# A change to a kernel

A Trainium2 kernel in Tile for eight cores. Each change is traced through the code before it is run; then its result is given, and at the end why.

## The inputs

From the reference program:

~~~python
kernel_name = 'mk_conv_preact_d1_conv_nchw768_a461b6'
_drawn_inputs = setup_float32
def setup_float32(seed: int = 0):
    np.random.seed(seed)
    _w = jnp.asarray
    def _rec_inputs():
        import jax
        import jax.numpy as jnp
        _gk = jax.random.key(0)
        x = -0.0001538 + 1 * jax.random.normal(jax.random.fold_in(_gk, 1), (8, 768, 32, 32), jnp.float32)
        return x
    x = _rec_inputs()
    def _L0_conv_setup():
        import jax, jax.numpy as jnp
        import numpy as np
        HEADS = 12
        key = jax.random.key(0)
        ks = jax.random.split(key, 5)
        B, C, H, W = (8, 768, 32, 32)
        s = 1.0 / np.sqrt(C)
        x = jax.random.normal(ks[0], (B, C, H, W), dtype=jnp.float32)
        Wq = jax.random.normal(ks[1], (C, C), dtype=jnp.float32) * s
        Wk = jax.random.normal(ks[2], (C, C), dtype=jnp.float32) * s
        Wv = jax.random.normal(ks[3], (C, C), dtype=jnp.float32) * s
        Wp = jax.random.normal(ks[4], (C, C), dtype=jnp.float32) * s
        return {'x': x, 'Wq': Wq, 'Wk': Wk, 'Wv': Wv, 'Wp': Wp}
    _L0_conv_all = _L0_conv_setup()
    _L0_conv_in = {k: v for k, v in _L0_conv_all.items() if k in ('Wq', 'Wk', 'Wv', 'Wp', )}
    del _L0_conv_all
    return {
        "x": x,
        "L0_conv_Wq": _L0_conv_in["Wq"],
        "L0_conv_Wk": _L0_conv_in["Wk"],
        "L0_conv_Wv": _L0_conv_in["Wv"],
        "L0_conv_Wp": _L0_conv_in["Wp"],
    }
def setup_float32(seed=0):
    import zlib
    import numpy as np
    out = dict(_drawn_inputs(seed))
    spreads = {}
    factors = {}
    for name, (base, spread) in spreads.items():
        noise = np.random.default_rng([zlib.crc32(name.encode()), seed]).standard_normal(out[name].shape)
        drawn = base * np.exp(spread * noise) if base else spread * noise
        out[name] = jnp.asarray(drawn.astype(out[name].dtype))
    for name, factor in factors.items():
        out[name] = (out[name] * factor).astype(out[name].dtype)
    return out
def setup_inputs():
    return {k: jnp.asarray(v).astype(jnp.bfloat16) for k, v in setup_float32(0).items()}
~~~

## The kernel

This version passes the check below.

~~~python
import ml_dtypes
import numpy as np
import concourse.bass as bass
import concourse.tile as tile
from concourse import mybir
from concourse.kernels.custom_comms.operand import get_peer_info
from concourse.libnrt import PhysicalAddress
from concourse.replica_groups import logical_to_physical_core_id
BF = mybir.dt.bfloat16
F32 = mybir.dt.float32
AF = mybir.ActivationFunctionType
ALU = mybir.AluOpType
ENG = mybir.EngineType
CHUNKS = [(0, 768), (768, 256)]
JP = 1
def input_shard_spec():
    return {"x": (("core_a", "core_b", "hbm"), None, None, None)}
def kernel(tc, ins, outs):
    nc = tc.nc
    xd = ins["x"].rearrange("o (p j) h w -> p (o j) (h w)", j=6)
    outd = outs[0].rearrange("b (p j) h w -> p b j (h w)", j=6)
    wd = {k: ins["L0_conv_W" + k] for k in "qkvp"}
    ident_d = nc.inline_tensor(np.eye(128).astype(ml_dtypes.bfloat16), name="ident_c")
    grp = np.kron(np.eye(32), np.full((4, 4), 1.0 / 24)).astype(np.float32)
    grp_d = nc.inline_tensor(grp, name="grp_c")
    from contextlib import ExitStack
    es = ExitStack()
    pers = es.enter_context(tc.sbuf_pool(name="pers", bufs=1))
    psS = es.enter_context(tc.psum_pool(name="psS", bufs=2))
    psV = es.enter_context(tc.psum_pool(name="psV", bufs=1))
    psM = es.enter_context(tc.psum_pool(name="psM", bufs=2))
    ptp = es.enter_context(tc.sbuf_pool(name="ptp", bufs=6))
    atp = es.enter_context(tc.sbuf_pool(name="atp", bufs=3))
    early = ExitStack()
    ep = early.enter_context(tc.sbuf_pool(name="early", bufs=1))
    x = pers.tile([128, 6, 1024], BF, name="x")
    ident = pers.tile([128, 128], BF, name="ident")
    G = pers.tile([128, 128], F32, name="G")
    kT = pers.tile([128, 6, 1024], BF, name="kT")
    qT = pers.tile([128, 6, 1024], BF, name="qT")
    V = pers.tile([128, 8, 12, 65], BF, name="V")
    aT = pers.tile([128, 6, 1024], BF, name="aT")
    WpT = pers.tile([128, 6, 768], BF, name="WpT")
    xn = ep.tile([128, 6, 1024], BF, name="xn")
    WT = {k: ep.tile([128, 6, 768], BF, name="WT" + k) for k in "qkv"}
    Wn = {k: ep.tile([128, 24, 192], BF, name="Wn" + k) for k in "kqvp"}
    def load_w(k, c0, c1, eng):
        for P in range(4):
            if k == "p":
                src = wd[k].rearrange("(C k) (ci P i) -> P k C ci i", k=32, P=4, i=32)[P]
                for ci in range(6):
                    eng.dma_start(out=Wn[k][32 * P : 32 * P + 32, c0:c1, 32 * ci : 32 * ci + 32], in_=src[:, c0:c1, ci, :])
            else:
                src = wd[k].rearrange("(C k) (P e) -> P k C e", k=32, P=4)[P]
                eng.dma_start(out=Wn[k][32 * P : 32 * P + 32, c0:c1, :], in_=src[:, c0:c1, :])
    Wf = {k: ep.tile([128, 768], BF, name="Wf" + k) for k in "kq"}
    nc.sync.dma_start(out=ident[:], in_=ident_d[:, :])
    for j in range(6):
        nc.sync.dma_start(out=x[:, j, :], in_=xd[:, j, :])
    for k in "kq":
        nc.sync.dma_start(out=Wf[k][:], in_=wd[k][0:128, :])
    nc.sync.dma_start(out=G[:], in_=grp_d[:, :])
    load_w("v", 0, 12, nc.sync)
    load_w("k", 4, 24, nc.sync)
    load_w("q", 4, 24, nc.sync)
    load_w("v", 12, 24, nc.sync)
    load_w("p", 0, 24, nc.sync)
    nc.gpsimd.memset(V[:, :, :, 64:65], 1.0)
    epst = pers.tile([128, 1], F32, name="epst")
    nc.gpsimd.memset(epst[:], 1e-5)
    warm = pers.tile([128, 1], F32, name="warm")
    nc.scalar.activation(warm[:], epst[:], AF.Sqrt)
    def wt_unit(k, t):
        def go():
            if k == "p":
                src = Wn[k][:, 4 * t : 4 * t + 4, :].rearrange("p C (j i) -> p j C i", j=6)
                dst = WpT
            else:
                src = Wn[k][:, 4 * t : 4 * t + 4, :].rearrange("p C (i j) -> p j C i", j=6)
                dst = WT[k]
            for j in range(6):
                nc.vector.transpose(dst[:, j, 128 * t : 128 * t + 128], src[:, j])
        return go
    DT, AT = (0, 2, 4, 5), (1, 3)
    st = pers.tile([128, 8, 6], F32, name="st")
    sa = pers.tile([128, 4], F32, name="sa")
    junk = ep.tile([128, 1024], BF, name="junk")
    for i, j in enumerate(DT):
        for h in range(2):
            nc.vector.bn_stats(st[:, 2 * i + h, :], x[:, j, 512 * h : 512 * h + 512])
    for i, j in enumerate(AT):
        nc.scalar.activation(junk[:], x[:, j, :], AF.Copy, accum_out=sa[:, i : i + 1])
        nc.scalar.activation(junk[:], x[:, j, :], AF.Square, accum_out=sa[:, 2 + i : 3 + i])
    for k in "kq":
        pm = psM.tile([128, 6, 128], BF, name="mt")
        for j in range(6):
            nc.tensor.transpose(pm[:, j, :], Wf[k][:, j:768:6], ident[:])
        nc.scalar.activation(WT[k][:, :, 0:128], pm[:], AF.Copy)
    sb = pers.tile([128, 2], F32, name="sb")
    nc.vector.tensor_reduce(sb[:], sa[:].rearrange("p (s i) -> p s i", i=2), axis=mybir.AxisListType.X, op=ALU.add)
    nc.vector.tensor_scalar(sb[:], sb[:], 1.0 / 1024, None, op0=ALU.mult)
    mv = pers.tile([128, 2], F32, name="mv")
    nc.vector.bn_aggr(mv[:], st[:])
    m2 = pers.tile([128, 2], F32, name="m2")
    nc.vector.scalar_tensor_tensor(mv[:, 1:2], mv[:, 0:1], mv[:, 0:1], mv[:, 1:2], op0=ALU.mult, op1=ALU.add)
    nc.vector.scalar_tensor_tensor(m2[:], mv[:], 4.0, sb[:], op0=ALU.mult, op1=ALU.add)
    gps = psV.tile([128, 2], F32, name="pv0")
    nc.tensor.matmul(gps[:], G[:], m2[:], start=True, stop=True)
    gs = pers.tile([128, 2], F32, name="gs")
    nc.vector.tensor_copy(gs[:], gps[:])
    nvar = pers.tile([128, 1], F32, name="nvar")
    nc.vector.scalar_tensor_tensor(nvar[:], gs[:, 0:1], gs[:, 0:1], gs[:, 1:2], op0=ALU.mult, op1=ALU.subtract)
    sd = pers.tile([128, 1], F32, name="sd")
    nc.scalar.activation(sd[:], nvar[:], AF.Sqrt, bias=epst[:], scale=-1.0)
    rstd = pers.tile([128, 1], F32, name="rstd")
    nc.vector.reciprocal(rstd[:], sd[:])
    nmr = pers.tile([128, 1], F32, name="nmr")
    nc.vector.scalar_tensor_tensor(nmr[:], gs[:, 0:1], -1.0, rstd[:], op0=ALU.mult, op1=ALU.mult)
    for j in range(6):
        if j in (2, 5):
            nc.scalar.activation(xn[:, j, :], x[:, j, :], AF.Identity, bias=nmr[:], scale=rstd[:])
        else:
            nc.vector.tensor_scalar(xn[:, j, :], x[:, j, :], gs[:, 0:1], rstd[:], op0=ALU.subtract, op1=ALU.mult)
    nc.scalar.activation(warm[:], epst[:], AF.Exp)
    def qk_unit(k, dst, pair, n0, w):
        def go():
            pm = psM.tile([128, w], F32, name="mt")
            for j in range(6):
                nc.tensor.matmul(pm[:], WT[k][:, j, pair * 128 : pair * 128 + 128], xn[:, j, n0 : n0 + w], start=j == 0, stop=j == 5)
            nc.vector.tensor_copy(dst[:, pair, n0 : n0 + w], pm[:])
        return go
    def v_unit(half, mt):
        def go():
            pm = psM.tile([128, 6, 64], F32, name="mt")
            for j in range(6):
                nc.tensor.matmul(pm[:], xn[:, j, mt * 128 : mt * 128 + 128], WT["v"][:, j, half * 384 : half * 384 + 384], start=j == 0, stop=j == 5)
            nc.vector.tensor_copy(V[:, mt, half * 6 : half * 6 + 6, 0:64], pm[:])
        return go
    macros = []
    for c, (n0, w) in enumerate(CHUNKS):
        nbs = w // 128
        for pair in range(6):
            blocks = [(mt, nb) for mt in range(8) for nb in range(nbs)]
            slots = [blocks[i : i + 4] for i in range(0, len(blocks), 4)]
            for i in range(0, len(slots), 2):
                macros.append((c, pair, slots[i : i + 2], i == 0, i + 2 >= len(slots)))
    first = {}
    last = {}
    fmt = {}
    for i, (c, pair, sl, _, _) in enumerate(macros):
        for q in sl:
            for mt, nb in q:
                fmt.setdefault((c, pair, mt), i)
    for i, (c, pair, _, _, _) in enumerate(macros):
        first.setdefault((c, pair), i)
        last[(c, pair)] = i
    fillers = []
    def add(dl, ea, cost, fn):
        fillers.append((dl, len(fillers), ea, cost, fn))
    for t in range(3):
        add(0.05, 0, 0, wt_unit("v", t))
    for t in range(3, 6):
        add(first[(0, 3)] - 3, 0, 0, wt_unit("v", t))
    for t in range(1, 6):
        add(first[(0, t)] - 2, 0, 0, wt_unit("k", t))
        add(first[(0, t)] - 2, 0, 0, wt_unit("q", t))
    for mt in range(8):
        add(fmt[(0, 0, mt)] + 1, 0, 1180, v_unit(0, mt))
    for mt in range(8):
        add(fmt[(0, 3, mt)] + 1, 0, 1180, v_unit(1, mt))
    for pair in range(6):
        f = first[(0, pair)]
        if pair:
            add(f, 0, 1580, qk_unit("k", kT, pair, 0, 512))
            add(f, 0, 1580, qk_unit("q", qT, pair, 0, 512))
            add(f, 0, 1580, qk_unit("q", qT, pair, 512, 512))
        add(fmt[(0, pair, 4)], 0, 1580, qk_unit("k", kT, pair, 512, 512))
    fillers = fillers
    late = []
    attn = {}
    def tr_unit(c, pair):
        n0, w = CHUNKS[c]
        nbs = w // 128
        def go():
            pm = psM.tile([128, w], BF, name="mt")
            for nb in range(nbs):
                nc.tensor.transpose(pm[:, nb * 128 : nb * 128 + 128], attn[(c, pair)][:, nb, :], ident[:])
            nc.vector.tensor_copy(aT[:, pair, n0 : n0 + w], pm[:])
        return go
    for c, (n0, w) in enumerate(CHUNKS):
        for pair in range(6):
            e = last[(c, pair)] + 2
            add(e + 0.5, e, 66 * w / 128, tr_unit(c, pair))
    for t in range(6):
        add(first[(1, 0)] - 14 + 2 * t, 12, 0, wt_unit("p", t))
    state = {}
    def S_mms(k):
        c, pair, slots, _, _ = macros[k]
        n0, w = CHUNKS[c]
        for si, sl in enumerate(slots):
            sp = psS.tile([128, 2, 512], F32, name="S")
            runs = []
            for i, (mt, nb) in enumerate(sl):
                if runs and runs[-1][0] == mt:
                    runs[-1][3] += 1
                else:
                    runs.append([mt, nb, i, 1])
            for mt, nb, i, cnt in runs:
                for h in range(2):
                    r = slice(64 * h, 64 * h + 64)
                    nc.tensor.matmul(
                        sp[:, h, i * 128 : (i + cnt) * 128],
                        kT[r, pair, mt * 128 : mt * 128 + 128],
                        qT[r, pair, n0 + nb * 128 : n0 + (nb + cnt) * 128],
                        start=True, stop=True,
                    )
            pt = ptp.tile([128, 2, 512], BF, name="PT")
            nc.scalar.activation(pt[:], sp[:], AF.Exp, scale=0.125)
            state[(k, si)] = pt
    pvt = {}
    def PV_mms(k):
        c, pair, slots, isf, isl = macros[k]
        n0, w = CHUNKS[c]
        nbs = w // 128
        if isf:
            pvt[0] = psV.tile([128, nbs, 65], F32, name="pv0")
            pvt[1] = psV.tile([128, nbs, 65], F32, name="pv1")
        for si, sl in enumerate(slots):
            pt = state.pop((k, si))
            for i, (mt, nb) in enumerate(sl):
                for h in range(2):
                    nc.tensor.matmul(
                        pvt[h][:, nb, :],
                        pt[:, h, i * 128 : i * 128 + 128],
                        V[:, mt, 2 * pair + h, :],
                        start=(mt == 0 and nb == 0), stop=(mt == 7 and nb == nbs - 1),
                        skip_group_check=True,
                    )
        if isl:
            at = atp.tile([128, nbs, 128], BF, name="attn")
            for h in range(2):
                rc = atp.tile([128, nbs, 1], F32, name="rc%d" % h)
                nc.vector.reciprocal(rc[:], pvt[h][:, :, 64:65])
                nc.vector.tensor_tensor(at[:, :, 64 * h : 64 * h + 64], pvt[h][:, :, 0:64], rc[:].to_broadcast([128, nbs, 64]), op=ALU.mult)
            attn[(c, pair)] = at
    def run_fillers(k, force=False):
        pass
    opened = {}
    def proj_unit(c, j, n0, w, ot, jj, off):
        def go():
            pm = psM.tile([128, w], F32, name="mt")
            for ci in range(6):
                nc.tensor.matmul(pm[:], WpT[:, ci, j : 768 : 6], aT[:, ci, n0 : n0 + w], start=ci == 0, stop=ci == 5)
            nc.vector.tensor_tensor(ot[:, jj, off : off + w], pm[:], x[:, j, n0 : n0 + w], op=ALU.add)
        return go
    ms = tc.manual_schedule(engines={ENG.PE, ENG.Activation})
    ms.__enter__()
    pk = psM.tile([128, 512], F32, name="mt")
    pq = psM.tile([128, 512], F32, name="mt")
    for j in (0, 1, 2, 3, 4, 5):
        nc.tensor.matmul(pk[:], WT["k"][:, j, 0:128], xn[:, j, 0:512], start=j == 0, stop=j == 5)
        nc.tensor.matmul(pq[:], WT["q"][:, j, 0:128], xn[:, j, 0:512], start=j == 0, stop=j == 5)
    nc.vector.tensor_copy(kT[:, 0, 0:512], pk[:])
    nc.scalar.activation(qT[:, 0, 0:512], pq[:], AF.Copy)
    qk_unit("q", qT, 0, 512, 512)()
    NM = len(macros)
    order = sorted(fillers)
    total = sum(f[3] for f in order)
    nph1 = first[(1, 0)]
    done_cost = 0.0
    def pump(k, lim, budget):
        used = 0.0
        while order:
            f = None
            for g in order:
                if g[2] <= k:
                    f = g
                    break
            if f is None:
                break
            if f[0] > lim and used >= budget:
                break
            order.remove(f)
            f[4]()
            used += f[3]
        return used
    ph1_cost = sum(f[3] for f in order if f[0] < nph1 + 1)
    for k in range(nph1):
        if k > 0:
            pass
        S_mms(k)
        if k > 0:
            PV_mms(k - 1)
        rem = sum(f[3] for f in order if f[0] < nph1)
        pump(k, k + 1, rem / (nph1 - k))
    pump(nph1, nph1, 0)
    early.close()
    lp = es.enter_context(tc.sbuf_pool(name="late", bufs=1))
    otp = es.enter_context(tc.sbuf_pool(name="otp", bufs=1))
    pieces = []
    for c, (n0, w) in enumerate(CHUNKS):
        for j0 in range(0, 6, JP):
            rv = lp.tile([128, 7, JP * w], BF, name="rv_%d_%d" % (c, j0))
            ot = otp.tile([128, JP, w], BF, name="ot_%d_%d" % (c, j0))
            pieces.append((c, j0, rv, ot))
    def add_proj(c):
        n0, w = CHUNKS[c]
        e = last[(c, 5)] + 2
        for c2, j0, rv, ot in pieces:
            if c2 != c:
                continue
            for jj in range(JP):
                for o in range(0, w, 512):
                    ww = min(512, w - o)
                    order.append((NM + 1, 10000 + len(order), e, 6 * ww * 0.513, proj_unit(c, j0 + jj, n0 + o, ww, ot, jj, o)))
    add_proj(0)
    order.sort()
    for k in range(nph1, NM):
        S_mms(k)
        PV_mms(k - 1)
        rem = sum(f[3] for f in order if f[2] < NM)
        pump(k, k + 1, rem / (NM - k))
    PV_mms(NM - 1)
    pump(NM + 10, NM + 10, 0)
    add_proj(1)
    pump(NM + 10, NM + 10, 0)
    ms.__exit__(None, None, None)
    with tc.collective(replica_groups=[list(range(8))], shared_outs=[p[2][:] for p in pieces], sems=len(pieces)) as cc:
        for arm in tc.SwitchCoreId([ENG.Pool, ENG.SP], n=128):
            r = arm.logical % 8
            base = arm.logical - r
            pas = [PhysicalAddress.from_phys(logical_to_physical_core_id(base + i, arm.node_id_4), node_id=arm.node_id_4) for i in range(8)]
            if r == 0:
                cc.wait_entry_barrier(synchronizes=[p[2][:] for p in pieces])
                infos = [get_peer_info(pas[i], pas[0]) for i in range(1, 8)]
                tot = sum(bin(i.peer_dma_mask).count("1") for i in infos)
                for i, (c, j0, rv, ot) in enumerate(pieces):
                    n0, w = CHUNKS[c]
                    for jj in range(JP):
                        nc.sync.dma_start(out=outd[:, 0, j0 + jj, n0 : n0 + w], in_=ot[:, jj, :])
                    cc.wait_inc(cc.sems[i], tot, acquire=[rv[:]])
                    for jj in range(JP):
                        nc.sync.dma_start(out=outd[:, 1:8, j0 + jj, n0 : n0 + w], in_=rv[:, :, jj * w : (jj + 1) * w])
            else:
                pi = get_peer_info(pas[r], pas[0])
                for i, (c, j0, rv, ot) in enumerate(pieces):
                    cc.remote_dma(rv[:, r - 1, :], ot[:].rearrange("p j n -> p (j n)"), remote_sem=cc.sems[i], pid=pi.peer_pid, routing_id=pi.peer_routing_id, dma_engine_mask=pi.peer_dma_mask)
    es.close()
~~~

## The check

Each version is built for the chip and then run in the instruction-level simulator with its race detector on. The run must end, and the outputs must be finite and agree with the reference within bounds. A version can fail by a data race, a semaphore race, a deadlock, NaN or inf, wrong values, a read of memory that it has not written, or a refusal by the build. The simulator fills memory that was never written with NaN and refuses most reads of bytes that still belong to an earlier tile. Tile gives a tile its slot at its first write; tiles of one tag take their slots in the order in which the code first writes them, while other ready work may be reordered; a deadlock over slots is found when the kernel is built.

## Change 1, to the kernel above

~~~diff
--- before.py
+++ after.py
@@ -1,18 +1,21 @@
+from contextlib import ExitStack
 import ml_dtypes
 import numpy as np
 import concourse.bass as bass
 import concourse.tile as tile
-from concourse import mybir
+from concourse import bass_isa, mybir
 from concourse.kernels.custom_comms.operand import get_peer_info
 from concourse.libnrt import PhysicalAddress
 from concourse.replica_groups import logical_to_physical_core_id
 BF = mybir.dt.bfloat16
 F32 = mybir.dt.float32
+I32 = mybir.dt.int32
 AF = mybir.ActivationFunctionType
 ALU = mybir.AluOpType
+AX = mybir.AxisListType
 ENG = mybir.EngineType
-CHUNKS = [(0, 768), (768, 256)]
-JP = 1
+CHUNKS = [(0, 512), (512, 256), (768, 256)]
+SAFE = 1120.0
 def input_shard_spec():
     return {"x": (("core_a", "core_b", "hbm"), None, None, None)}
 def kernel(tc, ins, outs):
@@ -23,14 +26,14 @@
     ident_d = nc.inline_tensor(np.eye(128).astype(ml_dtypes.bfloat16), name="ident_c")
     grp = np.kron(np.eye(32), np.full((4, 4), 1.0 / 24)).astype(np.float32)
     grp_d = nc.inline_tensor(grp, name="grp_c")
-    from contextlib import ExitStack
     es = ExitStack()
     pers = es.enter_context(tc.sbuf_pool(name="pers", bufs=1))
     psS = es.enter_context(tc.psum_pool(name="psS", bufs=2))
     psV = es.enter_context(tc.psum_pool(name="psV", bufs=1))
     psM = es.enter_context(tc.psum_pool(name="psM", bufs=2))
     ptp = es.enter_context(tc.sbuf_pool(name="ptp", bufs=6))
-    atp = es.enter_context(tc.sbuf_pool(name="atp", bufs=3))
+    atp = es.enter_context(tc.sbuf_pool(name="atp", bufs=8))
+    smp = es.enter_context(tc.sbuf_pool(name="smp", bufs=2))
     early = ExitStack()
     ep = early.enter_context(tc.sbuf_pool(name="early", bufs=1))
     x = pers.tile([128, 6, 1024], BF, name="x")
@@ -41,35 +44,49 @@
     V = pers.tile([128, 8, 12, 65], BF, name="V")
     aT = pers.tile([128, 6, 1024], BF, name="aT")
     WpT = pers.tile([128, 6, 768], BF, name="WpT")
-    xn = ep.tile([128, 6, 1024], BF, name="xn")
-    WT = {k: ep.tile([128, 6, 768], BF, name="WT" + k) for k in "qkv"}
+    xn = pers.tile([128, 6, 1024], BF, name="xn")
+    WT = {"q": pers.tile([128, 6, 768], BF, name="WTq")}
+    for k in "kv":
+        WT[k] = ep.tile([128, 6, 768], BF, name="WT" + k)
     Wn = {k: ep.tile([128, 24, 192], BF, name="Wn" + k) for k in "kqvp"}
-    def load_w(k, c0, c1, eng):
+    ok = pers.tile([128, 3, 6], F32, name="ok")
+    okc = pers.tile([128, 3], F32, name="okc")
+    flag = {c: pers.tile([128, 1], I32, name="flag%d" % c) for c in (0, 1)}
+    kn = pers.tile([128, 6], F32, name="kn")
+    def load_w(k, c0, c1):
         for P in range(4):
             if k == "p":
                 src = wd[k].rearrange("(C k) (ci P i) -> P k C ci i", k=32, P=4, i=32)[P]
                 for ci in range(6):
-                    eng.dma_start(out=Wn[k][32 * P : 32 * P + 32, c0:c1, 32 * ci : 32 * ci + 32], in_=src[:, c0:c1, ci, :])
+                    nc.sync.dma_start(out=Wn[k][32 * P : 32 * P + 32, c0:c1, 32 * ci : 32 * ci + 32], in_=src[:, c0:c1, ci, :])
             else:
                 src = wd[k].rearrange("(C k) (P e) -> P k C e", k=32, P=4)[P]
-                eng.dma_start(out=Wn[k][32 * P : 32 * P + 32, c0:c1, :], in_=src[:, c0:c1, :])
-    Wf = {k: ep.tile([128, 768], BF, name="Wf" + k) for k in "kq"}
+                nc.sync.dma_start(out=Wn[k][32 * P : 32 * P + 32, c0:c1, :], in_=src[:, c0:c1, :])
+    PEW = [("k", 0), ("q", 0), ("v", 0), ("v", 1), ("v", 2)]
+    Wf = {u: ep.tile([128, 768], BF, name="Wf%s%d" % u) for u in PEW}
     nc.sync.dma_start(out=ident[:], in_=ident_d[:, :])
     for j in range(6):
         nc.sync.dma_start(out=x[:, j, :], in_=xd[:, j, :])
-    for k in "kq":
-        nc.sync.dma_start(out=Wf[k][:], in_=wd[k][0:128, :])
+    for k, t in PEW[:2]:
+        nc.sync.dma_start(out=Wf[(k, t)][:], in_=wd[k][128 * t : 128 * t + 128, :])
     nc.sync.dma_start(out=G[:], in_=grp_d[:, :])
-    load_w("v", 0, 12, nc.sync)
-    load_w("k", 4, 24, nc.sync)
-    load_w("q", 4, 24, nc.sync)
-    load_w("v", 12, 24, nc.sync)
-    load_w("p", 0, 24, nc.sync)
-    nc.gpsimd.memset(V[:, :, :, 64:65], 1.0)
+    for k, t in PEW[2:]:
+        nc.sync.dma_start(out=Wf[(k, t)][:], in_=wd[k][128 * t : 128 * t + 128, :])
+    load_w("k", 4, 24)
+    load_w("q", 4, 24)
+    load_w("v", 12, 24)
+    load_w("p", 0, 24)
     epst = pers.tile([128, 1], F32, name="epst")
     nc.gpsimd.memset(epst[:], 1e-5)
     warm = pers.tile([128, 1], F32, name="warm")
     nc.scalar.activation(warm[:], epst[:], AF.Sqrt)
+    sel = {"k": pers.tile([128, 2], BF, name="selk"), "q": pers.tile([128, 2], BF, name="selq")}
+    for k, val in (("k", 1.0), ("q", 64.0)):
+        nc.gpsimd.memset(sel[k][:], 0.0)
+        for h in range(2):
+            nc.gpsimd.memset(sel[k][64 * h : 64 * h + 64, h : h + 1], val)
+    nc.gpsimd.memset(V[:, :, :, 64:65], 1.0)
+    nc.gpsimd.memset(aT[:], 0.0)
     def wt_unit(k, t):
         def go():
             if k == "p":
@@ -81,6 +98,8 @@
             for j in range(6):
                 nc.vector.transpose(dst[:, j, 128 * t : 128 * t + 128], src[:, j])
         return go
+    ms = tc.manual_schedule(engines={ENG.PE, ENG.Activation})
+    ms.__enter__()
     DT, AT = (0, 2, 4, 5), (1, 3)
     st = pers.tile([128, 8, 6], F32, name="st")
     sa = pers.tile([128, 4], F32, name="sa")
@@ -91,13 +110,25 @@
     for i, j in enumerate(AT):
         nc.scalar.activation(junk[:], x[:, j, :], AF.Copy, accum_out=sa[:, i : i + 1])
         nc.scalar.activation(junk[:], x[:, j, :], AF.Square, accum_out=sa[:, 2 + i : 3 + i])
-    for k in "kq":
-        pm = psM.tile([128, 6, 128], BF, name="mt")
+    wu = psV.tile([128, 512], F32, name="pv1")
+    def warm_pe(n):
+        for _ in range(n):
+            nc.tensor.matmul(wu[:], ident[:], x[:, 0, 0:512], start=True, stop=True)
+    def pe_wt(u, pool, name):
+        k, t = u
+        pm = pool.tile([128, 6, 128], BF, name=name)
         for j in range(6):
-            nc.tensor.transpose(pm[:, j, :], Wf[k][:, j:768:6], ident[:])
-        nc.scalar.activation(WT[k][:, :, 0:128], pm[:], AF.Copy)
+            nc.tensor.transpose(pm[:, j, :], Wf[u][:, j:768:6], ident[:])
+        return WT[k][:, :, 128 * t : 128 * t + 128], pm[:]
+    warm_pe(10)
+    for u in PEW[:2]:
+        d, s = pe_wt(u, psM, "mt")
+        nc.scalar.activation(d, s, AF.Copy)
+    vw = [pe_wt(PEW[2], psS, "S"), pe_wt(PEW[3], psS, "S")]
+    nc.gpsimd.tensor_copy(*vw[0])
+    nc.gpsimd.tensor_copy(*vw[1])
     sb = pers.tile([128, 2], F32, name="sb")
-    nc.vector.tensor_reduce(sb[:], sa[:].rearrange("p (s i) -> p s i", i=2), axis=mybir.AxisListType.X, op=ALU.add)
+    nc.vector.tensor_reduce(sb[:], sa[:].rearrange("p (s i) -> p s i", i=2), axis=AX.X, op=ALU.add)
     nc.vector.tensor_scalar(sb[:], sb[:], 1.0 / 1024, None, op0=ALU.mult)
     mv = pers.tile([128, 2], F32, name="mv")
     nc.vector.bn_aggr(mv[:], st[:])
@@ -106,6 +137,7 @@
     nc.vector.scalar_tensor_tensor(m2[:], mv[:], 4.0, sb[:], op0=ALU.mult, op1=ALU.add)
     gps = psV.tile([128, 2], F32, name="pv0")
     nc.tensor.matmul(gps[:], G[:], m2[:], start=True, stop=True)
+    warm_pe(4)
     gs = pers.tile([128, 2], F32, name="gs")
     nc.vector.tensor_copy(gs[:], gps[:])
     nvar = pers.tile([128, 1], F32, name="nvar")
@@ -116,18 +148,26 @@
     nc.vector.reciprocal(rstd[:], sd[:])
     nmr = pers.tile([128, 1], F32, name="nmr")
     nc.vector.scalar_tensor_tensor(nmr[:], gs[:, 0:1], -1.0, rstd[:], op0=ALU.mult, op1=ALU.mult)
-    for j in range(6):
-        if j in (2, 5):
-            nc.scalar.activation(xn[:, j, :], x[:, j, :], AF.Identity, bias=nmr[:], scale=rstd[:])
-        else:
-            nc.vector.tensor_scalar(xn[:, j, :], x[:, j, :], gs[:, 0:1], rstd[:], op0=ALU.subtract, op1=ALU.mult)
+    XO = (0, 1, 2, 3, 4, 5)
+    for h in range(2):
+        cs = slice(512 * h, 512 * h + 512)
+        for j in XO:
+            if j in (2, 5):
+                nc.scalar.activation(xn[:, j, cs], x[:, j, cs], AF.Identity, bias=nmr[:], scale=rstd[:])
+            else:
+                nc.vector.tensor_scalar(xn[:, j, cs], x[:, j, cs], gs[:, 0:1], rstd[:], op0=ALU.subtract, op1=ALU.mult)
     nc.scalar.activation(warm[:], epst[:], AF.Exp)
-    def qk_unit(k, dst, pair, n0, w):
+    def evac_k(pair, n0, w, pm):
+        nc.vector.tensor_copy(kT[:, pair, n0 : n0 + w], pm)
+    def evac_q(pair, n0, w, pm):
+        nc.scalar.activation(qT[:, pair, n0 : n0 + w], pm, AF.Copy, scale=0.125)
+    def qk_unit(k, pair, n0, w):
         def go():
             pm = psM.tile([128, w], F32, name="mt")
             for j in range(6):
                 nc.tensor.matmul(pm[:], WT[k][:, j, pair * 128 : pair * 128 + 128], xn[:, j, n0 : n0 + w], start=j == 0, stop=j == 5)
-            nc.vector.tensor_copy(dst[:, pair, n0 : n0 + w], pm[:])
+            (evac_k if k == "k" else evac_q)(pair, n0, w, pm[:])
+            sq_unit(k, pair, n0, w)
         return go
     def v_unit(half, mt):
         def go():
@@ -136,6 +176,78 @@
                 nc.tensor.matmul(pm[:], xn[:, j, mt * 128 : mt * 128 + 128], WT["v"][:, j, half * 384 : half * 384 + 384], start=j == 0, stop=j == 5)
             nc.vector.tensor_copy(V[:, mt, half * 6 : half * 6 + 6, 0:64], pm[:])
         return go
+    sqs = {}
+    def sq_unit(k, pair, n0, w):
+        t = smp.tile([128, w], BF, name="sq%s%d" % (k, n0 if k == "k" else 0))
+        src = (kT if k == "k" else qT)[:, pair, n0 : n0 + w]
+        nc.vector.tensor_tensor(t[:], src, src, op=ALU.mult)
+        sqs[(k, pair, n0)] = t
+    def norm_unit(pair):
+        def go():
+            pm = psM.tile([128, 24], F32, name="mt")
+            for i, (k, n0) in enumerate((("k", 0), ("k", 512), ("q", 0))):
+                for b in range(4):
+                    o = 8 * i + 2 * b
+                    nc.tensor.matmul(pm[:, o : o + 2], sqs[(k, pair, n0)][:, 128 * b : 128 * b + 128], sel[k][:], start=True, stop=True)
+            m = smp.tile([128, 2], F32, name="nm")
+            nc.vector.tensor_reduce(m[:, 0:1], pm[:, 0:16], axis=AX.X, op=ALU.max)
+            nc.vector.tensor_reduce(m[:, 1:2], pm[:, 16:24], axis=AX.X, op=ALU.max)
+            a = smp.tile([128, 2], F32, name="na")
+            nc.gpsimd.partition_all_reduce(a[:], m[:], 128, bass_isa.ReduceOp.max)
+            nc.vector.tensor_scalar(ok[:, 0, pair : pair + 1], a[:, 0:1], a[:, 1:2], SAFE, op0=ALU.add, op1=ALU.is_le)
+            nc.vector.tensor_copy(kn[:, pair : pair + 1], a[:, 0:1])
+        return go
+    def norm_hi_unit(pair):
+        def go():
+            pm = psM.tile([128, 2, 4], F32, name="mt")
+            for b in range(4):
+                nc.tensor.matmul(pm[:, b // 2, 2 * (b % 2) : 2 * (b % 2) + 2], sqs[("q", pair, 512)][:, 128 * b : 128 * b + 128], sel["q"][:], start=True, stop=True)
+            m = smp.tile([128, 2], F32, name="nm")
+            nc.vector.tensor_reduce(m[:], pm[:], axis=AX.X, op=ALU.max)
+            a = smp.tile([128, 2], F32, name="na")
+            nc.gpsimd.partition_all_reduce(a[:], m[:], 128, bass_isa.ReduceOp.max)
+            nc.vector.tensor_scalar(ok[:, 1:3, pair], a[:], kn[:, pair : pair + 1], SAFE, op0=ALU.add, op1=ALU.is_le)
+        return go
+    def exact(n0, w):
+        for pair in range(6):
+            for nb in range(w // 128):
+                ns = slice(n0 + nb * 128, n0 + nb * 128 + 128)
+                at = atp.tile([128, 128], BF, name="xat")
+                for h in range(2):
+                    r = slice(64 * h, 64 * h + 64)
+                    sp = psS.tile([128, 2, 512], F32, name="S")
+                    for i in range(2):
+                        nc.tensor.matmul(sp[:, i, :], qT[r, pair, ns], kT[r, pair, 512 * i : 512 * i + 512], start=True, stop=True)
+                    mx = smp.tile([128, 1], F32, name="mx")
+                    nc.vector.tensor_reduce(mx[:], sp[:], axis=AX.XY, op=ALU.max)
+                    nc.vector.tensor_scalar(mx[:], mx[:], -1.0, None, op0=ALU.mult)
+                    z = smp.tile([128, 1], F32, name="z")
+                    p = ptp.tile([128, 2, 512], BF, name="PT")
+                    nc.scalar.activation(p[:], sp[:], AF.Exp, bias=mx[:], accum_out=z[:])
+                    tp = psM.tile([128, 8, 128], BF, name="mt")
+                    for mt in range(8):
+                        nc.tensor.transpose(tp[:, mt, :], p[:, mt // 4, 128 * (mt % 4) : 128 * (mt % 4) + 128], ident[:])
+                    pt = ptp.tile([128, 8, 128], BF, name="PT")
+                    nc.vector.tensor_copy(pt[:], tp[:])
+                    o = psM.tile([128, 64], F32, name="mt")
+                    for mt in range(8):
+                        nc.tensor.matmul(o[:], pt[:, mt, :], V[:, mt, 2 * pair + h, 0:64], start=mt == 0, stop=mt == 7)
+                    nc.vector.reciprocal(z[:], z[:])
+                    nc.vector.tensor_scalar(at[:, r], o[:], z[:], None, op0=ALU.mult)
+                tq = psM.tile([128, 128], BF, name="mt")
+                nc.tensor.transpose(tq[:], at[:], ident[:])
+                nc.vector.tensor_copy(aT[:, pair, ns], tq[:])
+    def guard(g, cs):
+        with_c = [CHUNKS[c] for c in cs]
+        nc.vector.tensor_reduce(okc[:, cs[0] : cs[-1] + 1], ok[:, cs[0] : cs[-1] + 1, :], axis=AX.X, op=ALU.min)
+        if len(cs) > 1:
+            nc.vector.tensor_reduce(okc[:, cs[0] : cs[0] + 1], okc[:, cs[0] : cs[-1] + 1], axis=AX.X, op=ALU.min)
+            for c in cs[1:]:
+                nc.vector.tensor_copy(okc[:, c : c + 1], okc[:, cs[0] : cs[0] + 1])
+        nc.vector.tensor_copy(flag[g][:], okc[:, cs[0] : cs[0] + 1])
+        v = nc.values_load(flag[g][0:1, 0:1], engines=(ENG.PE, ENG.Activation, ENG.DVE), min_val=0, max_val=1)
+        with tc.If(v == 0, preferred_fallthrough_block=False):
+            exact(with_c[0][0], sum(w for _, w in with_c))
     macros = []
     for c, (n0, w) in enumerate(CHUNKS):
         nbs = w // 128
@@ -144,40 +256,45 @@
             slots = [blocks[i : i + 4] for i in range(0, len(blocks), 4)]
             for i in range(0, len(slots), 2):
                 macros.append((c, pair, slots[i : i + 2], i == 0, i + 2 >= len(slots)))
-    first = {}
-    last = {}
-    fmt = {}
+    NM = len(macros)
+    first, last, fmt = {}, {}, {}
     for i, (c, pair, sl, _, _) in enumerate(macros):
+        first.setdefault((c, pair), i)
+        last[(c, pair)] = i
         for q in sl:
             for mt, nb in q:
                 fmt.setdefault((c, pair, mt), i)
-    for i, (c, pair, _, _, _) in enumerate(macros):
-        first.setdefault((c, pair), i)
-        last[(c, pair)] = i
-    fillers = []
+    nph1 = first[(1, 0)]
+    order = []
     def add(dl, ea, cost, fn):
-        fillers.append((dl, len(fillers), ea, cost, fn))
-    for t in range(3):
-        add(0.05, 0, 0, wt_unit("v", t))
-    for t in range(3, 6):
-        add(first[(0, 3)] - 3, 0, 0, wt_unit("v", t))
+        order.append((dl, len(order) + 1000 * len(state), ea, cost, fn))
+    state, pvt, attn = {}, {}, {}
+    seq = []
     for t in range(1, 6):
-        add(first[(0, t)] - 2, 0, 0, wt_unit("k", t))
-        add(first[(0, t)] - 2, 0, 0, wt_unit("q", t))
-    for mt in range(8):
+        seq += [("k", t), ("q", t)]
+        if t == 2:
+            seq += [("v", 3), ("v", 4), ("v", 5)]
+    seq += [("p", t) for t in range(6)]
+    for i, (k, t) in enumerate(seq):
+        add(0.9 * i + (1 if i else 0), max(0, int(0.9 * i)), 0, wt_unit(k, t))
+    for mt in range(2, 8):
         add(fmt[(0, 0, mt)] + 1, 0, 1180, v_unit(0, mt))
     for mt in range(8):
-        add(fmt[(0, 3, mt)] + 1, 0, 1180, v_unit(1, mt))
+        add(fmt[(0, 3, mt)] + 0.9, 0, 1180, v_unit(1, mt))
     for pair in range(6):
         f = first[(0, pair)]
         if pair:
-            add(f, 0, 1580, qk_unit("k", kT, pair, 0, 512))
-            add(f, 0, 1580, qk_unit("q", qT, pair, 0, 512))
-            add(f, 0, 1580, qk_unit("q", qT, pair, 512, 512))
-        add(fmt[(0, pair, 4)], 0, 1580, qk_unit("k", kT, pair, 512, 512))
-    fillers = fillers
-    late = []
-    attn = {}
+            add(f - 2, 0, 1580, qk_unit("k", pair, 0, 512))
+            add(f - 2, 0, 1580, qk_unit("k", pair, 512, 512))
+            add(f - 2, 0, 1580, qk_unit("q", pair, 0, 512))
+            add(f - 1, f - 2, 350, norm_unit(pair))
+        f = first[(1, pair)]
+        add(f - 2, 0, 1580, qk_unit("q", pair, 512, 512))
+        add(f - 1, f - 2, 120, norm_hi_unit(pair))
+    G0 = first[(0, 5)] + 1
+    add(G0, G0, 0, lambda: guard(0, [0]))
+    G1 = first[(1, 5)] + 1
+    add(G1, G1, 0, lambda: guard(1, [1, 2]))
     def tr_unit(c, pair):
         n0, w = CHUNKS[c]
         nbs = w // 128
@@ -185,15 +302,13 @@
             pm = psM.tile([128, w], BF, name="mt")
             for nb in range(nbs):
                 nc.tensor.transpose(pm[:, nb * 128 : nb * 128 + 128], attn[(c, pair)][:, nb, :], ident[:])
-            nc.vector.tensor_copy(aT[:, pair, n0 : n0 + w], pm[:])
+            d = aT[:, pair, n0 : n0 + w]
+            nc.vector.scalar_tensor_tensor(d, pm[:], okc[:, c : c + 1], d, op0=ALU.mult, op1=ALU.add)
         return go
     for c, (n0, w) in enumerate(CHUNKS):
         for pair in range(6):
-            e = last[(c, pair)] + 2
+            e = max(last[(c, pair)] + 2, G0 + 1 if c == 0 else G1 + 1)
             add(e + 0.5, e, 66 * w / 128, tr_unit(c, pair))
-    for t in range(6):
-        add(first[(1, 0)] - 14 + 2 * t, 12, 0, wt_unit("p", t))
-    state = {}
     def S_mms(k):
         c, pair, slots, _, _ = macros[k]
         n0, w = CHUNKS[c]
@@ -215,9 +330,8 @@
                         start=True, stop=True,
                     )
             pt = ptp.tile([128, 2, 512], BF, name="PT")
-            nc.scalar.activation(pt[:], sp[:], AF.Exp, scale=0.125)
+            nc.scalar.activation(pt[:], sp[:], AF.Exp, scale=ok[:, c, pair : pair + 1])
             state[(k, si)] = pt
-    pvt = {}
     def PV_mms(k):
         c, pair, slots, isf, isl = macros[k]
         n0, w = CHUNKS[c]
@@ -239,110 +353,88 @@
         if isl:
             at = atp.tile([128, nbs, 128], BF, name="attn")
             for h in range(2):
-                rc = atp.tile([128, nbs, 1], F32, name="rc%d" % h)
+                rc = smp.tile([128, nbs, 1], F32, name="rc%d" % h)
                 nc.vector.reciprocal(rc[:], pvt[h][:, :, 64:65])
                 nc.vector.tensor_tensor(at[:, :, 64 * h : 64 * h + 64], pvt[h][:, :, 0:64], rc[:].to_broadcast([128, nbs, 64]), op=ALU.mult)
             attn[(c, pair)] = at
-    def run_fillers(k, force=False):
-        pass
-    opened = {}
-    def proj_unit(c, j, n0, w, ot, jj, off):
+    def proj_unit(c, j, n0, w):
         def go():
             pm = psM.tile([128, w], F32, name="mt")
             for ci in range(6):
                 nc.tensor.matmul(pm[:], WpT[:, ci, j : 768 : 6], aT[:, ci, n0 : n0 + w], start=ci == 0, stop=ci == 5)
-            nc.vector.tensor_tensor(ot[:, jj, off : off + w], pm[:], x[:, j, n0 : n0 + w], op=ALU.add)
-        return go
-    ms = tc.manual_schedule(engines={ENG.PE, ENG.Activation})
-    ms.__enter__()
+            nc.vector.tensor_tensor(x[:, j, n0 : n0 + w], pm[:], x[:, j, n0 : n0 + w], op=ALU.add)
+        return go
     pk = psM.tile([128, 512], F32, name="mt")
     pq = psM.tile([128, 512], F32, name="mt")
-    for j in (0, 1, 2, 3, 4, 5):
+    for j in XO:
         nc.tensor.matmul(pk[:], WT["k"][:, j, 0:128], xn[:, j, 0:512], start=j == 0, stop=j == 5)
         nc.tensor.matmul(pq[:], WT["q"][:, j, 0:128], xn[:, j, 0:512], start=j == 0, stop=j == 5)
-    nc.vector.tensor_copy(kT[:, 0, 0:512], pk[:])
-    nc.scalar.activation(qT[:, 0, 0:512], pq[:], AF.Copy)
-    qk_unit("q", qT, 0, 512, 512)()
-    NM = len(macros)
-    order = sorted(fillers)
-    total = sum(f[3] for f in order)
-    nph1 = first[(1, 0)]
-    done_cost = 0.0
+    evac_k(0, 0, 512, pk[:])
+    evac_q(0, 0, 512, pq[:])
+    sq_unit("k", 0, 0, 512)
+    sq_unit("q", 0, 0, 512)
+    d, s = pe_wt(PEW[4], psS, "S")
+    nc.vector.tensor_copy(d, s)
+    qk_unit("k", 0, 512, 512)()
+    wt_unit(*seq[0])()
+    order.remove(min(order))
+    v_unit(0, 0)()
+    v_unit(0, 1)()
+    norm_unit(0)()
     def pump(k, lim, budget):
         used = 0.0
-        while order:
-            f = None
-            for g in order:
-                if g[2] <= k:
-                    f = g
-                    break
-            if f is None:
-                break
-            if f[0] > lim and used >= budget:
+        while True:
+            order.sort()
+            f = next((g for g in order if g[2] <= k), None)
+            if f is None or (f[0] > lim and used >= budget):
                 break
             order.remove(f)
             f[4]()
             used += f[3]
-        return used
-    ph1_cost = sum(f[3] for f in order if f[0] < nph1 + 1)
-    for k in range(nph1):
-        if k > 0:
-            pass
+    rvs = {}
+    for k in range(NM):
+        if k == nph1:
+            early.close()
+            lp = es.enter_context(tc.sbuf_pool(name="late", bufs=1))
+            for c, (n0, w) in enumerate(CHUNKS):
+                for j in range(6):
+                    rvs[(c, j)] = lp.tile([128, 7, w], BF, name="rv_%d_%d" % (c, j))
+        for c in (0, 1):
+            if k == last[(c, 5)] + 2:
+                for j in range(6):
+                    add(NM + 1, k, 6 * CHUNKS[c][1] * 0.513, proj_unit(c, j, *CHUNKS[c]))
         S_mms(k)
-        if k > 0:
+        if k:
             PV_mms(k - 1)
-        rem = sum(f[3] for f in order if f[0] < nph1)
-        pump(k, k + 1, rem / (nph1 - k))
-    pump(nph1, nph1, 0)
-    early.close()
-    lp = es.enter_context(tc.sbuf_pool(name="late", bufs=1))
-    otp = es.enter_context(tc.sbuf_pool(name="otp", bufs=1))
-    pieces = []
-    for c, (n0, w) in enumerate(CHUNKS):
-        for j0 in range(0, 6, JP):
-            rv = lp.tile([128, 7, JP * w], BF, name="rv_%d_%d" % (c, j0))
-            ot = otp.tile([128, JP, w], BF, name="ot_%d_%d" % (c, j0))
-            pieces.append((c, j0, rv, ot))
-    def add_proj(c):
-        n0, w = CHUNKS[c]
-        e = last[(c, 5)] + 2
-        for c2, j0, rv, ot in pieces:
-            if c2 != c:
-                continue
-            for jj in range(JP):
-                for o in range(0, w, 512):
-                    ww = min(512, w - o)
-                    order.append((NM + 1, 10000 + len(order), e, 6 * ww * 0.513, proj_unit(c, j0 + jj, n0 + o, ww, ot, jj, o)))
-    add_proj(0)
-    order.sort()
-    for k in range(nph1, NM):
-        S_mms(k)
-        PV_mms(k - 1)
-        rem = sum(f[3] for f in order if f[2] < NM)
-        pump(k, k + 1, rem / (NM - k))
+        if k < nph1:
+            rem = sum(f[3] for f in order if f[0] < nph1)
+            pump(k, k + 1, rem / (nph1 - k))
+        else:
+            rem = sum(f[3] for f in order if f[2] < NM)
+            pump(k, k + 1, rem / (NM - k))
     PV_mms(NM - 1)
     pump(NM + 10, NM + 10, 0)
-    add_proj(1)
-    pump(NM + 10, NM + 10, 0)
+    for j in range(6):
+        proj_unit(2, j, *CHUNKS[2])()
     ms.__exit__(None, None, None)
-    with tc.collective(replica_groups=[list(range(8))], shared_outs=[p[2][:] for p in pieces], sems=len(pieces)) as cc:
+    pieces = [(c, j) for c in range(len(CHUNKS)) for j in range(6)]
+    with tc.collective(replica_groups=[list(range(8))], shared_outs=[rvs[p][:] for p in pieces], sems=len(pieces)) as cc:
         for arm in tc.SwitchCoreId([ENG.Pool, ENG.SP], n=128):
             r = arm.logical % 8
             base = arm.logical - r
             pas = [PhysicalAddress.from_phys(logical_to_physical_core_id(base + i, arm.node_id_4), node_id=arm.node_id_4) for i in range(8)]
             if r == 0:
-                cc.wait_entry_barrier(synchronizes=[p[2][:] for p in pieces])
+                cc.wait_entry_barrier(synchronizes=[rvs[p][:] for p in pieces])
                 infos = [get_peer_info(pas[i], pas[0]) for i in range(1, 8)]
                 tot = sum(bin(i.peer_dma_mask).count("1") for i in infos)
-                for i, (c, j0, rv, ot) in enumerate(pieces):
+                for i, (c, j) in enumerate(pieces):
                     n0, w = CHUNKS[c]
-                    for jj in range(JP):
-                        nc.sync.dma_start(out=outd[:, 0, j0 + jj, n0 : n0 + w], in_=ot[:, jj, :])
-                    cc.wait_inc(cc.sems[i], tot, acquire=[rv[:]])
-                    for jj in range(JP):
-                        nc.sync.dma_start(out=outd[:, 1:8, j0 + jj, n0 : n0 + w], in_=rv[:, :, jj * w : (jj + 1) * w])
+                    nc.sync.dma_start(out=outd[:, 0, j, n0 : n0 + w], in_=x[:, j, n0 : n0 + w])
+                    cc.wait_inc(cc.sems[i], tot, acquire=[rvs[(c, j)][:]])
+                    nc.sync.dma_start(out=outd[:, 1:8, j, n0 : n0 + w], in_=rvs[(c, j)][:])
             else:
                 pi = get_peer_info(pas[r], pas[0])
-                for i, (c, j0, rv, ot) in enumerate(pieces):
-                    cc.remote_dma(rv[:, r - 1, :], ot[:].rearrange("p j n -> p (j n)"), remote_sem=cc.sems[i], pid=pi.peer_pid, routing_id=pi.peer_routing_id, dma_engine_mask=pi.peer_dma_mask)
+                for i, (c, j) in enumerate(pieces):
+                    n0, w = CHUNKS[c]
+                    cc.remote_dma(rvs[(c, j)][:, r - 1, :], x[:, j, n0 : n0 + w], remote_sem=cc.sems[i], pid=pi.peer_pid, routing_id=pi.peer_routing_id, dma_engine_mask=pi.peer_dma_mask)
     es.close()
~~~

### Trace

**1. Hunks in order.**
- Imports and constants: adds `bass_isa`, `I32`, `AX`, three chunks (512, 256, 256 columns) and `SAFE`.
- Pools: `atp` goes to 8 bufs and `smp` (2 bufs) is new. `xn` and `WTq` move from `early` to `pers`. `ok`, `okc`, `flag`, `kn` and `sel` are new.
- Loads: five `Wf` tiles replace two, and the first v load (blocks 0 to 12) goes.
- Memsets: `sel`, and `aT` zeroed.
- `manual_schedule` opens earlier. `warm_pe` writes `wu` (tag `pv1`). `pe_wt` transposes into `psM` or `psS`. Two `nc.gpsimd.tensor_copy` calls evacuate v tiles.
- `xn` is normalised in halves, and q is scaled by 0.125 at evacuation.
- New units: `sq_unit`, `norm_unit`, `norm_hi_unit`, `exact` and `guard` (an `If`).
- Fillers are reordered. `tr_unit` multiplies by `okc` and adds into `aT`, and the Exp scale becomes a pointer.
- `proj_unit` adds into `x`; `ot` is gone. The collective sends `x`, with 18 pieces.

**2. SBUF in the late phase.** `pers` large tiles: x, kT, qT, aT and xn at 12288 give 61440; V 12480; WpT and WTq 18432; ident and G 768. That is 93120. The small `pers` tiles at 32-byte granularity come to 832. `ptp` is 6 × 2048 = 12288. `atp` is 8 × (1024 + 256) = 10240. `smp` holds three 1024-byte squares twice, 6144, plus six small tags twice, 384. `late` is 6 × (7168 + 3584 + 3584) = 86016. The sum is 209024 bytes, under about 208 KiB by about 3,800. In the early phase `early` is 18432 + 36864 + 7680 + 2048 = 65024, which is smaller. On the printed tiles it fits.

**3. PSUM.** `psS` holds 2 × 4096 bytes (4 banks), `psV` two tags (2 banks) and `psM` 2 banks: 8 in all. `wu` `[128, 512]` F32 fills one bank exactly, and `tp` `[128, 8, 128]` BF is 2048 bytes. The three v tiles of 1536 bytes take slots of tag `S`. Nothing overflows.

**4. Does each evacuation of `pe_wt` use an engine that can reach PSUM?** `pe_wt` makes `pm = pool.tile([128, 6, 128], BF, name=name)` and returns `WT[k][:, :, 128 * t : 128 * t + 128], pm[:]`. By trips over `PEW`:
- ("k",0) and ("q",0) use `psM`, read by `nc.scalar.activation(d, s, AF.Copy)`. ScalarE reads PSUM at any dtype, so these are legal.
- ("v",0) and ("v",1): `vw = [pe_wt(PEW[2], psS, "S"), pe_wt(PEW[3], psS, "S")]`, where `psS` is `tc.psum_pool(name="psS", bufs=2)`.
- ("v",2) uses `psS`, read by `nc.vector.tensor_copy(d, s)`, which is legal.

For the middle pair the reader is `nc.gpsimd.tensor_copy(*vw[0])`. Unpacked, the destination is `WT["v"][:, :, 0:128]` in SBUF and the source is `pm[:]`, a PSUM tile. The second call has the same form, with destination columns 128:256.

The Trainium skill's PSUM page gives GpSimd neither a PSUM read nor a PSUM write port, and says any GpSimd instruction with a PSUM operand fails the verifier ("GPSIMD Instructions cannot access PSUM"). The call names `nc.gpsimd` explicitly and not `nc.any`, so no routing can move it to another engine. It sits outside any condition and is built for every core. The operand is illegal on every schedule.

**5. Are the other GpSimd additions legal?** The memsets of `sel`, `V` and `aT` are in SBUF. `partition_all_reduce(a[:], m[:], ...)` takes two `smp` tiles, also SBUF. The offence is confined to the two copies.

**6. V weights before first use.** `v_unit(0, 0)` reads `WT["v"][:, j, 0:384]`, that is tiles 0 to 2. Tiles 0 and 1 come from the two GpSimd copies and tile 2 from the vector copy, all written in program order before it. Were the copies legal, the read would be covered. Half 1 needs tiles 3 to 5, which are `seq` entries 4 to 6 with deadlines near 4.6 to 6.4; `v_unit(1, 0)` is due at 12.9. `load_w("v", 12, 24)` fills their `Wn` blocks.

**7. Squares and slots.** `sqk0`, `sqk512` and `sqq0` have 2 bufs each. `norm_unit(0)` is emitted before the pump starts. Pair 1 has qk deadline 2 and norm early limit 2; pair 2 has 6 and 6. Could qk run more than two pairs ahead of norm? The budget per macro is roughly 43000 / 24, about 1800, which is one qk or v unit, and the v units with deadlines 1 to 4 compete with it. A deep run-ahead does not appear from these numbers, though a full emission list was not formed.

**8. `okc` and `aT`.** `tr_unit` for chunk 0 has early limit at least `G0 + 1`, after `guard(0, [0])` writes `okc[:, 0:1]`. Chunks 1 and 2 wait for `G1 + 1`, and `guard(1, [1, 2])` writes both columns. `aT` is zeroed, so the add of `pm * okc` has a defined base. When `ok` is 1 the Exp scale is 1, with q already scaled by 0.125. The values close.

**9. The Exp's scale before its writer.** `S_mms(0)` reads `ok[:, 0, 0:1]`, written by `norm_unit(0)()` before the loop. For pair 1, first macro 4, the norm has deadline 3 and is forced at k = 2. Chunk 1 pair 0 reads `ok[:, 1, 0]` at macro 24; `norm_hi_unit(0)` has deadline 23. All are covered.

**10. The collective.** `x` replaces `ot` as source, written by the projections before `remote_dma` reads it. `rvs[(c, j)][:, r - 1, :]` is `[128, w]`, matching `x[:, j, n0 : n0 + w]`. Pieces and sems both number 18. How `values_load` and `If` behave inside `manual_schedule` is not shown and is left out of the verdict.

**11. Weighing.** The one certain fault is step 4: two GpSimd copies whose source is a PSUM tile. It is met while the kernel is built, before any schedule or value matters. The slot run-ahead of step 7 and the margin of about 3,800 bytes of step 2 are only possible troubles. The forecast is a refusal by the build at `nc.gpsimd.tensor_copy(*vw[0])`.

Verdict before the run: the build refuses it (chance of passing: 4 in 100).

### Result

The version was refused by the build.

~~~text
ValueError: I-265 (InstTensorCopy): ins[0], tensor 'S_251', is in PSUM, which the Pool engine (nc.gpsimd) cannot read or write, and the compiler refuses it. Issue this instruction on nc.vector or nc.scalar, or give it a tensor in SBUF
~~~

## Trying a fix

Step 4 found this fault. The message's `S_251` is a tile of tag `S` that `pe_wt` takes from `psS`, and `nc.gpsimd.tensor_copy(*vw[0])` hands it to Pool as `ins[0]`. The call on `vw[1]` makes the same slip, so both move to VectorE, which already evacuates `PEW[4]`.

~~~diff
--- before.py
+++ after.py
@@ -126,6 +126,6 @@
         nc.scalar.activation(d, s, AF.Copy)
     vw = [pe_wt(PEW[2], psS, "S"), pe_wt(PEW[3], psS, "S")]
-    nc.gpsimd.tensor_copy(*vw[0])
-    nc.gpsimd.tensor_copy(*vw[1])
+    nc.vector.tensor_copy(*vw[0])
+    nc.vector.tensor_copy(*vw[1])
     sb = pers.tile([128, 2], F32, name="sb")
     nc.vector.tensor_reduce(sb[:], sa[:].rearrange("p (s i) -> p s i", i=2), axis=AX.X, op=ALU.add)
~~~

VectorE may read bf16 from PSUM and write `WT["v"]` in SBUF, so no Pool operand in PSUM is left. Both copies free their `S` slots before `PEW[4]` needs one. The patch adds no bytes. The risks were hidden before: about 3,800 bytes of margin, `values_load` and `If` inside `manual_schedule`, and a third `sqq0` tile, pair 2 of the high half, likely emitted at macro 20 while `norm_hi_unit(0)` waits for macro 22. Chance of passing: 72 in 100.

The patched version deadlocked.

~~~text
concourse.bass_interp.DeadlockException: Deadlock detected!
Tile sqq0_1457 (needed by I-1458, InstTensorTensor from kernel.py::183) is waiting for a slot of tag 'sqq0' (without tag= or offset=, a tile's tag is its name) of pool 'smp' (bufs=2); all of that tag's slots are held by sqq0_1378, sqq0_1414.
Tile PT_1510 (needed by I-1501, BassTileConditionalBlock from kernel.py::249) is waiting for a slot of tag 'PT' (without tag= or offset=, a tile's tag is its name) of pool 'ptp' (bufs=6); only 2 of that tag's slots are held (by PT_1462, PT_1467), but this control-flow block can't start until as many are free as its body uses.
If the tiles on a line above must be live at the same time, raise bufs= for their tag or give some of them another tag.
[cut]
~~~

### A second try, on top of the first

The first fault is gone; a deadlock that it hid now shows. The message is cut. `guard(0, [0])` is emitted at macro 21 after `S_mms(21)`, whose two tiles likely are `PT_1462` and `PT_1467`. `PV_mms(21)`, their reader, follows the block on the manually ordered PE. The block finds four of six `PT` slots free and wants more, so it waits on work behind itself. The high-half `qk_unit("q", pair, 512, 512)` has early limit 0: by the pump's budgets pairs 0, 1 and 2 come at macros 18, 19 and 20, but `norm_hi_unit(0)` at 22, beyond the block. Two `sqq0` slots cannot hold three squares. The body needs slots of its own within the old space, and each high q unit must keep step with its norm.

~~~diff
--- before.py
+++ after.py
@@ -32,5 +32,6 @@
     psV = es.enter_context(tc.psum_pool(name="psV", bufs=1))
     psM = es.enter_context(tc.psum_pool(name="psM", bufs=2))
-    ptp = es.enter_context(tc.sbuf_pool(name="ptp", bufs=6))
+    ptp = es.enter_context(tc.sbuf_pool(name="ptp", bufs=4))
+    xpp = es.enter_context(tc.sbuf_pool(name="xpp", bufs=2))
     atp = es.enter_context(tc.sbuf_pool(name="atp", bufs=8))
     smp = es.enter_context(tc.sbuf_pool(name="smp", bufs=2))
@@ -223,10 +224,10 @@
                     nc.vector.tensor_scalar(mx[:], mx[:], -1.0, None, op0=ALU.mult)
                     z = smp.tile([128, 1], F32, name="z")
-                    p = ptp.tile([128, 2, 512], BF, name="PT")
+                    p = xpp.tile([128, 2, 512], BF, name="XP")
                     nc.scalar.activation(p[:], sp[:], AF.Exp, bias=mx[:], accum_out=z[:])
                     tp = psM.tile([128, 8, 128], BF, name="mt")
                     for mt in range(8):
                         nc.tensor.transpose(tp[:, mt, :], p[:, mt // 4, 128 * (mt % 4) : 128 * (mt % 4) + 128], ident[:])
-                    pt = ptp.tile([128, 8, 128], BF, name="PT")
+                    pt = xpp.tile([128, 8, 128], BF, name="XP")
                     nc.vector.tensor_copy(pt[:], tp[:])
                     o = psM.tile([128, 64], F32, name="mt")
@@ -290,5 +291,5 @@
             add(f - 1, f - 2, 350, norm_unit(pair))
         f = first[(1, pair)]
-        add(f - 2, 0, 1580, qk_unit("q", pair, 512, 512))
+        add(f - 2, f - 2, 1580, qk_unit("q", pair, 512, 512))
         add(f - 1, f - 2, 120, norm_hi_unit(pair))
     G0 = first[(0, 5)] + 1
~~~

Four `PT` slots cover macros k - 1 and k, and two `XP` slots cover `p` and `pt`; six tiles of 2048 bytes remain in all. Each high q unit and its norm now fall in the same pump, so at most one high square is unread. `S` and `mt` slots before the block are freed by readers that precede it. The cut lines may name another tag, and the block's values and races have not yet been tried. Chance of passing: 77 in 100.

The patched version passed the check.

The run confirms the three edits together; none was tried alone, nor was the patched version run on a chip. It cures the deadlock, giving up a third macro's `PT` slots and early high-half q units. `S_251` as the tile of `vw[0]` stays likely: its message names no call. The chunk-0 `qk_unit` calls keep early limit 0 while `norm_unit` waits for `f - 2`. By the pump's budgets they leave at most one unread square of each tag, so they need no bound here; a change of costs or deadlines would call for a recount.

## Why change 1 failed

The refusal follows from the operand's memory alone. The Trainium skill's PSUM page gives GpSimd no PSUM access. Before the change v was built by `wt_unit` on VectorE from SBUF, and the two PE-built tiles went through ScalarE.

The deadlock has its own rule. A control-flow block starts only when, of each tag whose tiles its body makes itself, as many slots are free as the body uses, and a slot held by a tile whose reader comes after the block on an engine in manual order is not freed in time. `exact` drew on the tag `PT`, which the attention loop keeps filled across `guard`. Likewise a producer unit that outruns its consumer by more tiles than its tag has slots must wait for the consumer to free one, and that is a deadlock only where the consumer in turn cannot proceed. The high-half q unit could start at any macro, its norm only at `f - 2`, and PE's order puts `norm_hi_unit(0)` behind the block, so the wait for `sqq0` may only follow from the wait for `PT`. The kernel before the change had no `If` and no squares, so neither wait could arise in it. No run separates the two waits, so which of them alone would deadlock is open.

On a chip. The build refuses this version, so no program exists and nothing reaches a chip.

The trace in hindsight. Step 4 decided the refusal: it unpacked `vw` and found GpSimd reading PSUM. The sums of steps 2 and 3 recount correctly.

Step 7 goes wrong at four points. "43000 / 24" is low: the due costs, five chunk-0 transposes included, are 44990, giving 1875. "which is one qk or v unit": 1580 is below that budget, so `pump` takes a second. "deadlines 1 to 4": the half-0 v units left to `pump` are `mt` 2 to 7, due at 2 to 4. "A deep run-ahead does not appear": recounted, the high-half q units of pairs 0, 1, 2 and 3 are emitted at k = 18, 19, 20 and 21, before `norm_hi_unit(0)` at 22. The first try's run reported a tile waiting on both `sqq0` slots.

Step 10 left `If` under `manual_schedule` out of the verdict, and step 11 called the run-ahead "only possible". The same run showed the block waiting for `PT` slots; no step had counted which tiles are held when `guard` is emitted. The patched version passed, with `If` still inside the manual schedule.

To carry over. When a change moves an evacuation to GpSimd or hides its operands behind a helper's returned pair, unpack the pair and check which pool each operand came from: GpSimd may take no PSUM tile. When it adds an `If` inside a manual order, count for each tag of its body the slots still held by tiles that are read after the block.
